# A change to a kernel

A Trainium2 kernel in raw Bass. Each change is traced through the code before it is run; then its result is given, and at the end why.

## The inputs

From the reference program:

~~~python
kernel_name = 'mk_adj_preln_d2_adj_r2_7977ea'
_drawn_inputs = setup_inputs
def setup_inputs(seed: int=0):
    np.random.seed(seed)
    _w = jnp.asarray
    def _rec_inputs():
        import jax
        import jax.numpy as jnp
        _gk = jax.random.key(seed)
        x = -0.0005207 + 1.001 * jax.random.normal(jax.random.fold_in(_gk, 1), (8192, 128), jnp.float32)
        _a = jax.random.bernoulli(jax.random.fold_in(_gk, 2), 0.000976562, (8192, 8192))
        adj = _a.astype(jnp.int32)
        return (x, adj)
    x, adj = _rec_inputs()
    def _L0_gnn_setup():
        import jax, jax.numpy as jnp
        import numpy as np
        N, D, H = (4096, 128, 128)
        KEEP_RATIO = 0.5
        TEMP = 1.0
        COS_EPS = 0.0001
        NEG = -9000000000000000.0
        def _cos_normalize(x):
            n = jnp.linalg.norm(x, axis=-1, keepdims=True)
            return x / jnp.maximum(n, COS_EPS)
        key = jax.random.key(seed)
        k1, k2, k3, k4 = jax.random.split(key, 4)
        features = jax.random.normal(k1, (N, D), dtype=jnp.float32)
        adj = jax.random.randint(k2, (N, N), 0, 2, dtype=jnp.int32)
        Wq = jax.random.normal(k3, (H, D), dtype=jnp.float32) * 0.001
        Wk = jax.random.normal(k4, (H, D), dtype=jnp.float32) * 0.001
        return {'features': features, 'adj': adj, 'Wq': Wq, 'Wk': Wk}
    _L0_gnn_all = _L0_gnn_setup()
    _L0_gnn_in = {k: v for k, v in _L0_gnn_all.items() if k in ('Wq', 'Wk')}
    del _L0_gnn_all
    def _L1_gnn_setup():
        import jax, jax.numpy as jnp
        import numpy as np
        N = 4096
        D_IN = 128
        D_OUT = 128
        NEG_INF = -9000000000000000.0
        key = jax.random.key(seed)
        k1, k2, k3, k4 = jax.random.split(key, 4)
        node_features = jax.random.normal(k1, (N, D_IN), dtype=jnp.float32)
        adjacency_matrix = jax.random.randint(k2, (N, N), 0, 2, dtype=jnp.int32)
        W = jax.random.normal(k3, (D_OUT, D_IN), dtype=jnp.float32) / np.sqrt(D_IN)
        b_W = jnp.zeros((D_OUT,), dtype=jnp.float32)
        a_vec = jax.random.normal(k4, (2 * D_OUT,), dtype=jnp.float32) / np.sqrt(2 * D_OUT)
        b_a = jnp.zeros((1,), dtype=jnp.float32)
        return {'node_features': node_features, 'adjacency_matrix': adjacency_matrix, 'W': W, 'b_W': b_W, 'a_vec': a_vec, 'b_a': b_a}
    _L1_gnn_all = _L1_gnn_setup()
    _L1_gnn_in = {k: v for k, v in _L1_gnn_all.items() if k in ('W', 'b_W', 'a_vec', 'b_a')}
    del _L1_gnn_all
    return {'x': x, 'adj': adj, 'L0_gnn_Wq': _L0_gnn_in['Wq'], 'L0_gnn_Wk': _L0_gnn_in['Wk'], 'L1_gnn_W': _L1_gnn_in['W'], 'L1_gnn_b_W': _L1_gnn_in['b_W'], 'L1_gnn_a_vec': _L1_gnn_in['a_vec'], 'L1_gnn_b_a': _L1_gnn_in['b_a']}
def setup_inputs(seed=0):
    import zlib
    import numpy as np
    out = dict(_drawn_inputs(seed))
    spreads = {'L1_gnn_b_W': (0.0, 0.1)}
    factors = {}
    for name, (base, spread) in spreads.items():
        noise = np.random.default_rng([zlib.crc32(name.encode()), seed]).standard_normal(out[name].shape)
        drawn = base * np.exp(spread * noise) if base else spread * noise
        out[name] = jnp.asarray(drawn.astype(out[name].dtype))
    for name, factor in factors.items():
        out[name] = (out[name] * factor).astype(out[name].dtype)
    return out
~~~

## The kernel

This version passes the check below. Parts that the changes do not touch are left out, as marked.

~~~python
import concourse.bass as bass
from concourse import mybir
from contextlib import ExitStack
class Chain:
    def __init__(self, eng, sem):
        self.eng, self.sem, self.at, self.n = eng, sem, 0, 0
    def __call__(self, instruction):
        self.n += 1
        instruction.then_inc(self.sem, 1)
        self.eng.wait_ge(self.sem, self.at + self.n)
    def add(self, instruction):
        self.n += 1
        instruction.then_inc(self.sem, 1)
        return self.n
    def wait(self, n):
        self.eng.wait_ge(self.sem, self.at + n)
    def loop(self, i, first, per):
        self.start, self.first, self.per = self.at + self.n, first, per
        self.at, self.n = self.start + (i - first) * per, 0
    def ended(self, end):
        assert self.n == self.per, (self.n, self.per)
        self.at, self.n = self.start + (end - self.first) * self.per, 0
def peel(eng, link, first, end, body):
    before = link.n if link else 0
# ... lines 25 to 32 left out
def adjacency_layers(nc, x, adj, wq, wk, w, b_w, a_vec, b_a, out):
    fp32, fp16, bf16, i32, fp8 = mybir.dt.float32, mybir.dt.float16, mybir.dt.bfloat16, mybir.dt.int32, mybir.dt.float8e4
    ALU, ACT, AX = mybir.AluOpType, mybir.ActivationFunctionType, mybir.AxisListType
    N, D = x.shape
    P = 128
    T = N // P
# ... lines 39 to 41 left out
    BITS, POS = 16, 8
    WORDS = N // BITS
# ... lines 44 to 48 left out
    assert HALF == 1 << POS and BITS + POS <= 24
    S, K = 24, 5
    QT, C = 8, 27
    NQ = T // QT
    SPAN = ((0, 4), (2, 8), (5, 11), (8, 14), (12, 18), (15, 21), (18, 24), (21, 27))
    GIVEN = (range(0, 4), range(4, 8), range(8, 11), range(11, 14), range(14, 18), range(18, 21), range(21, 24), range(24, 27))
    SETS = ((range(0, 2), range(2, 4)), (range(4, 6), range(6, 8)), (range(8, 11),), (range(11, 14),),
            (range(14, 16), range(16, 18)), (range(18, 21),), (range(21, 24),), (range(24, 27),))
    MOST, WIDE = 4, 6 * P
    SLOTS = K + MOST
    PAIRED = [(end - first) for first, end in SPAN]
    AT1, MASKS1 = 8, 10
    GR1, CR1 = 7, 28
    RN, ONE = D, D + 1
    ROW = D + 2
    CODE, ID, OFF, REC = D, D + S, D + S + 1, D + S + 2
    EPS, COS_EPS, LEAK, KEEP = 1e-5, 1e-4, 0.2, 0.5
    FAR = 1e38
    OUT = float(1 << 113)
    DENSE_FAR = 3e38
    RING, PIECE_BITS = 7, 4
    PIECE, PIECES = PIECE_BITS * WORDS, BITS // PIECE_BITS
    GR, CR, HR, DR = 6, 20, 8, 3
    BEHIND, LISTS = 5, 3
    LEAD = 3
    AHEAD = 2 * LEAD
    tab0 = nc.dram_tensor("tab0", (N + 1, ROW), fp32).ap()
    tab1 = nc.dram_tensor("tab1", (N + 1, ROW), fp32).ap()
    kp_tab = nc.dram_tensor("kp_tab", (N, D), fp32).ap()
    adj_t = adj.rearrange("(t p) c -> t p c", p=P)
    out_t = out.rearrange("(t p) c -> t p c", p=P)
    x_t = x.rearrange("(t p) c -> p t c", p=P)
    adj_b = adj.rearrange("(b p s) c -> b s p c", p=P, s=TB)
    out_b = out.rearrange("(b p s) c -> b s p c", p=P, s=TB)
    x_b = x.rearrange("(b p s) c -> p b s c", p=P, s=TB)
    def rows_of(tab, t, n):
        return tab[1 + t * P:1 + (t + n) * P, :].rearrange("(s p) c -> p s c", p=P)
    def block_rows_of(tab, t, n):
        b, s = divmod(t, TB)
        return tab[1 + b * TB * P:1 + (b + 1) * TB * P, :].rearrange("(p s) c -> p s c", s=TB)[:, s:s + n, :]
    ctx = ExitStack()
    with ctx:
# ... lines 91 to 94 left out
        ident, below, iota = sb("ident", [P, P]), sb("below", [P, P]), sb("iota", [P, WIDE], fp16)
        slot_at, shift = sb("slot_at", [P, S]), sb("shift", [P, QT])
        ones16 = sb("ones16", [1, P], bf16)
        word_at = sb("word_at", [1, WORDS], bf16)
        fold = sb("fold", [P, BITS, P], bf16)
# ... lines 100 to 117 left out
        flag, st = sb("flag", [1, 1], i32), sb("st", [P, 8])
        A_W = RING * PIECE + T * REC + (GR * K + CR) * ROW + CR * REC
        arena = sb("arena", [P, A_W])
        pos = [0]
        def take(n):
            pos[0] += n
            assert pos[0] <= A_W
            return arena[:, pos[0] - n:pos[0]]
        ring = [take(PIECE) for _ in range(RING)]
# ... lines 127 to 136 left out
        assert pos[0] <= g_at + (GR * K + CR) * ROW
# ... lines 138 to 152 left out
        lnv, root0, newton, eps = sb("lnv", [P, 2]), sb("root0", [P, 2]), sb("newton", [P, 2]), sb("eps", [P, 1])
        eps_kept = sb("eps_kept", [P, 1])
        deviation, norm = [sb(f"deviation{p}", [P, TB]) for p in range(4)], [sb(f"norm{p}", [P, 2 * TB]) for p in range(2)]
        norm2, rnorm = [sb(f"norm2{p}", [P, 2 * TB]) for p in range(2)], [sb(f"rnorm{p}", [P, 2 * TB]) for p in range(4)]
        den = [sb(f"den{p}", [P, 1]) for p in range(2)]
        top = sb("top", [P, 2, 2, TOP])
        keys = sb("keys", [P, 2, HALF])
        edge_row = R[0][0:1, 0:2 * ROW].rearrange("p (a c) -> p a c", a=2)
        FLAT = 4 * TOP
        keyi, wi = sb("keyi", [P, FLAT], i32), sb("wi", [P, FLAT], i32)
        wpos = sb("wpos", [P, 2, 2 * TOP])
        left = [sb(f"left{r}", [P, FLAT])[:, :] for r in range(ROUNDS)]
        tbit = [sb(f"tbit{r}", [P, FLAT], i32) for r in range(ROUNDS - 1)]
        expo = [sb(f"expo{r}", [P, 2, 2 * TOP], i32) for r in range(ROUNDS - 1)]
        expo.append(keyi[:, :].rearrange("p (a s) -> p a s", a=2))
        cand = sb("cand", [P, 2, ROUNDS, 2 * TOP])
        got = sb("got", [P, 2, S])
        own_fix = sb("own_fix", [P, 2])
        sel, hit = sb("sel", [P, MOST]), sb("hit", [P, MOST, S])
        ps = [ctx.enter_context(nc.psum_tensor(f"ps{i}", [P, 512], fp32))[:, :] for i in range(8)]
        keys_ps = ps[0:2]
        pv_ps, E_ps, second_ps, off_ps = ps[2:4], ps[4:6], ps[6], ps[7]
        off0_ps = ps[2]
        def spread(a, n):
            return a.unsqueeze(2).to_broadcast([P, a.shape[1], n])
        def repeat(a, n):
            return a.unsqueeze(1).to_broadcast([P, n, a.shape[1]])
        s_w, s_const, s_cpool, s_cdve = sem("weights_loaded"), sem("constants_made"), sem("pool_chain"), sem("const_chain")
        s_wt, s_edge, s_edged = sem("weights_multiplied"), sem("edge_rows_stored"), sem("edge_rows_made")
        s_asum, s_wcopied = sem("avec_summed"), sem("weights_copied")
        s_x = [sem(f"x_loaded_{b}") for b in range(8)]
        s_adj = [sem(f"adj_loaded_{r}") for r in range(RING)]
        s_piece = sem("piece_folded")
        def load_piece(sp, m):
            t, f = m // PIECES, m % PIECES
            sp.dma_start(ring_i[m % RING], adj_b[t // TB, t % TB, :, f * PIECE:(f + 1) * PIECE]).then_inc(s_adj[m % RING], 16)
        def loads_sync(sp):
            def load_x(b):
                sp.dma_start(res[:, 8 * b:8 * b + 8, :].rearrange("p (b s) c -> p b s c", s=TB),
                             x_b[:, 2 * b:2 * b + 2, :, :]).then_inc(s_x[b], 16)
            load_x(0)
            for k, m in enumerate((wq, wk, w)):
                sp.dma_start(wraw[:, k * D:(k + 1) * D], m).then_inc(s_w, 16)
# ... lines 196 to 202 left out
            for m in range(RING):
# ... lines 204 to 209 left out
        def constants_gpsimd(pool):
            link = Chain(pool, s_cpool)
            link(nc.gpsimd.memset(ident[:, :], 0.0))
            nc.gpsimd.affine_select(out=ident[:, :], in_=ident[:, :], compare_op=ALU.not_equal,
                                    fill=1.0, base=0, pattern=[[-1, P]], channel_multiplier=1).then_inc(s_const, 1)
            nc.gpsimd.memset(column[:, :], 1.0).then_inc(s_const, 1)
            nc.gpsimd.memset(ones16[:, :], 1.0).then_inc(s_const, 1)
            nc.gpsimd.iota(word_at[:, :], [[0, 2], [1, HALF]], base=0, channel_multiplier=0,
# ... lines 218 to 234 left out
        def weights_tensor(pe):
            pe.wait_ge(s_const, 2)
            pe.wait_ge(s_w, 128)
            nc.tensor.transpose(ps[3][:, 0:D], wraw[:, 0:D], ident[:, :])
            nc.tensor.transpose(ps[3][:, D:2 * D], wraw[:, D:2 * D], ident[:, :])
            nc.tensor.matmul(ps[3][:, 2 * D:3 * D], wraw[:, D:2 * D], wraw[:, 0:D], start=True, stop=True).then_inc(s_wt, 1)
            nc.tensor.transpose(ps[7][:, 0:D], wraw[:, 2 * D:3 * D], ident[:, :])
            nc.tensor.matmul(ps[7][:, D:D + 2], wraw[:, 2 * D:3 * D], avec[:, :], start=True, stop=True)
            nc.tensor.matmul(ps[7][:, 2 * D:3 * D], column[0:1, 0:1].to_broadcast([1, P]), brow[0:1, 0:D], start=True, stop=True)
            pe.wait_ge(s_asum, 1)
            nc.tensor.matmul(ps[7][:, 3 * D:3 * D + 1], bcol[:, 0:1].to_broadcast([P, P]), asum[:, :], start=True, stop=False)
            nc.tensor.matmul(ps[7][:, 3 * D:3 * D + 1], column[0:1, 0:1].to_broadcast([1, P]), brow[0:1, D:D + 1], start=False,
                             stop=True).then_inc(s_wt, 1)
        def constants_vector(dve, link):
# ... lines 249 to 261 left out
            for b in range(BITS):
                nc.vector.tensor_scalar(fold[:, b, :], ident[:, :], float(1 << (POS + b + ONE8)), None,
                                        ALU.mult).then_inc(s_cdve, 1)
        MADE = 2 + HR + 2 + QT + BITS
        def weights_vector(dve):
# ... lines 267 to 269 left out
            nc.vector.tensor_scalar(proj[:, 0:2 * D], ps[3][:, 0:2 * D], 1.0 / KEEP, None, ALU.mult).then_inc(s_wcopied, 1)
            nc.vector.tensor_scalar(proj[:, 2 * D:3 * D], ps[3][:, 2 * D:3 * D], KEEP ** -2, None,
                                    ALU.mult).then_inc(s_wcopied, 1)
            dve.wait_ge(s_wt, 2)
            nc.vector.tensor_copy(wa[:, :], ps[7][:, 0:ROW]).then_inc(s_wcopied, 1)
            nc.vector.tensor_copy(bias[:, :], ps[7][:, 2 * D:3 * D]).then_inc(s_wcopied, 1)
            nc.vector.tensor_copy(c0[:, :], ps[7][:, 3 * D:3 * D + 1]).then_inc(s_wcopied, 1)
        COPIED = 5
        class Second:
# ... lines 279 to 318 left out
            def tensor_tr(self, pe, i):
# ... lines 320 to 322 left out
                for p in range(2):
                    last = nc.tensor.transpose(second_ps[:, p * D:(p + 1) * D], h2[:, p, :], ident[:, :])
                last.then_inc(self.tr, 1)
            def scalar_hT(self, act, i):
# ... lines 327 to 329 left out
                nc.scalar.activation(hT2[:, :], second_ps[:, 0:2 * D], ACT.Copy,
                                     accum_out=hsum[:, i:i + 1]).then_inc(self.hT, 1)
            def tensor_pr(self, pe, i):
                pe.wait_ge(self.hT, i + 1)
                for p in range(2):
                    last = nc.tensor.matmul(second_ps[:, p * 256:p * 256 + ROW], hT2[:, p * D:(p + 1) * D], wa[:, :],
                                            start=True, stop=True)
                last.then_inc(self.pr, 1)
            def scalar_rows(self, act, i):
# ... lines 339 to 341 left out
                got_ps = second_ps.rearrange("p (s c) -> p s c", s=2)
# ... lines 343 to 353 left out
        s_free, s_n, s_off = sem("keys_free"), sem("spill_counts"), sem("spill_offsets")
# ... lines 355 to 360 left out
        s_ch0, s_flagT, s_flag, s_miss = sem("l0_chain"), sem("flag_transposed"), sem("flag_set"), sem("flag_columns")
# ... lines 362 to 368 left out
        assert pos[0] <= RING * PIECE
# ... lines 370 to 374 left out
        assert pos[0] - g_at <= (GR * K + CR) * ROW + CR * REC
        negm, share = sb("negm", [P, 2]), sb("share", [P, 2])
        T_ps, WT_ps, out_ps = (ps[0], ps[1], ps[6], ps[7]), ps[2:4], ps[4:6]
        on_diag = [prod[p][:, 0:MOST, :] for p in range(2)]
        mean_ps = ps[5]
# ... lines 380 to 452 left out
        def lists_tensor(pe):
# ... lines 454 to 464 left out
            def transposes(t):
# ... lines 466 to 469 left out
                for c in range(n):
                    last = nc.tensor.transpose(WT_ps[c // 4][:, c % 4 * P:(c % 4 + 1) * P],
                                               sc[p][:, K + c * P:K + (c + 1) * P], ident[:, :])
# ... lines 473 to 491 left out
        def lists_scalar(act):
# ... lines 493 to 503 left out
            def own_weights(t):
# ... lines 505 to 511 left out
                for s in range(K):
                    last = nc.scalar.activation(diag[p][:, s, :], ident[:, :], ACT.Copy, scale=sc[p][:, s:s + 1])
# ... lines 514 to 523 left out
        def lists_vector(dve):
            link = Chain(dve, s_ch1)
            def spread_scores(t):
                h, u = divmod(t, QT)
                dve.wait_ge(s_gs[u], 16 * len(GIVEN[u]) * (h + 1))
                for a, b, e in on_ring(t):
                    nc.vector.tensor_tensor(on_diag[t % 2][:, a:b, :], repeat(ident[:, :], b - a),
# ... lines 531 to 546 left out
            nc.vector.tensor_reduce(hmean[:, :], hsum[:, :], AX.X, ALU.add).then_inc(s_hm, 1)
# ... lines 548 to 551 left out
            for t in range(T):
# ... lines 553 to 561 left out
                for a, b, bank, at in window(t):
                    nc.vector.scalar_tensor_tensor(out=sc[p][:, K + a * P:K + b * P], in0=T_ps[bank][:, at * P:(at + b - a) * P],
# ... lines 564 to 571 left out
                link(nc.vector.tensor_reduce(negm[:, p:p + 1], whole, AX.X, ALU.max))
# ... lines 573 to 589 left out
        class Dense:
# ... lines 591 to 631 left out
            def tensor(self, pe):
                pe.wait_ge(self.row, 16 if self.over else NL)
                for c in range(CH):
                    if c >= 2:
                        pe.wait_ge(self.wide, c - 1)
                    if self.over:
                        last = nc.tensor.matmul(ps[c % 2], column[0:1, 0:1].to_broadcast([1, P]), e_d[0:1, c * 512:(c + 1) * 512], start=True, stop=True)
                    else:
                        for s in range(4):
                            last = nc.tensor.transpose(ps[c % 2][:, s * P:(s + 1) * P], e_t[:, 4 * c + s, :], ident[:, :])
# ... lines 642 to 644 left out
                def tile(t, first):
                    if not self.over:
                        pe.wait_ge(self.own, 16 * (t + 1))
                        nc.tensor.transpose(ps[7][:, 0:P], own_d, ident[:, :]).then_inc(self.k_ps, 1)
                        pe.wait_ge(self.kT, t + 1)
                        for c in range(CH):
                            if not first or c >= 4:
                                pe.wait_ge(self.exp, CH * t + c - 3)
                            nc.tensor.matmul(ps[c % 4], kT, wide[:, c * 512:(c + 1) * 512], start=True,
# ... lines 654 to 656 left out
                    def add_up(c):
                        pe.wait_ge(self.blocks_sb, CH * t + c + 1)
                        for s in range(4):
                            last = nc.tensor.matmul(ps[6][:, 0:D], pT[c % 2][:, s * P:(s + 1) * P], feat[:, 4 * c + s, 0:D],
                                                    start=c == 0 and s == 0, stop=c == CH - 1 and s == 3)
                        last.then_inc(self.summed, 1)
                    for c in range(CH):
                        pe.wait_ge(self.masked, t + 1 if self.over else CH * t + c + 1)
                        for s in range(4):
                            a = c * 512 + s * P
                            last = nc.tensor.transpose(ps[4 + c % 2][:, s * P:(s + 1) * P], e_d[:, a:a + P], ident[:, :])
# ... lines 668 to 673 left out
            def scalar(self, act):
                def tile(t, first):
                    if self.over:
                        act.wait_ge(self.scores, t + 1)
                        nc.scalar.activation(e_d, e_d, ACT.Exp, bias=st[:, 1:2], accum_out=st[:, 4:5]).then_inc(self.masked, 1)
                    else:
                        for c in range(CH):
# ... lines 681 to 683 left out
                            nc.scalar.activation(e_c[c % 2], ps[c % 4], ACT.Exp).then_inc(self.exp, 1)
                    for c in range(CH):
# ... lines 686 to 688 left out
                        nc.scalar.copy(pT[c % 2], ps[4 + c % 2]).then_inc(self.blocks_sb, 1)
                peel(act, None, 0, T, tile)
                act.wait_ge(self.rows, T)
            def vector(self, dve):
# ... lines 693 to 699 left out
                for c in range(CH):
                    dve.wait_ge(self.wide_ps, c + 1)
                    nc.vector.tensor_copy(wide[:, c * 512:(c + 1) * 512], ps[c % 2]).then_inc(self.wide, 1)
# ... lines 703 to 705 left out
                top_s, far, den_d, none, keep = (st[:, c:c + 1] for c in (0, 1, 4, 5, 6))
                def row(a, t):
                    return a[:, bass.ds(t, 1), 0:D].rearrange("p o c -> p (o c)")
                def first_layer(t, first):
                    dve.wait_ge(self.k_ps, t + 1)
                    nc.vector.tensor_copy(kT, ps[7][:, 0:P]).then_inc(self.kT, 1)
# ... lines 712 to 717 left out
                    link(nc.vector.tensor_reduce(den_d, e_d, AX.X, ALU.add))
# ... lines 719 to 725 left out
                    nc.vector.scalar_tensor_tensor(out=row(res, t), in0=ps[6][:, 0:D], scalar=den_d, in1=row(res, t),
                                                   op0=ALU.mult, op1=ALU.add).then_inc(self.rows, 1)
                def second_layer(t, first):
# ... lines 729 to 734 left out
                    link(nc.vector.tensor_reduce(top_s, e_d, AX.X, ALU.max))
# ... lines 736 to 742 left out
                    nc.vector.scalar_tensor_tensor(out=out_d, in0=ps[6][:, 0:D], scalar=den_d, in1=row(res, t),
# ... lines 744 to 776 left out
        def either(eng, rows, lists):
            eng.wait_ge(s_flag, 1)
            with eng.If(eng.value_load(flag[0:1, 0:1], min_val=0, max_val=N) > 0):
                rows(eng)
                eng.nop()
            with eng.Else():
                lists(eng)
                eng.nop()
        early = [1, 3, 4, 6, 8, 10, 12]
        assert len(early) == AHEAD + 1 and early[-1] < NB - 1
        LAGS = ((12, 8), (24, 7), (36, 6), (48, 5), (T, 4))
        def lag(t):
            return next(n for end, n in LAGS if t < end)
        late = (AHEAD, AHEAD + 1)
        scanned = {t - lag(t): t for t in range(AHEAD + 2, T)}
        decoded = {-1: LEAD, **{2 * i + 1 - lag(2 * i): i for i in range(LEAD + 1, PAIRS)}}
        soon = {i for i in range(LEAD + 1, PAIRS) if lag(2 * i) == 4}
        compacted = {t + 1: i for t, i in decoded.items() if i not in soon}
        placed = {t + 1: i for t, i in compacted.items()}
        placed_soon = {t + 1: i for t, i in decoded.items() if i in soon}
        assert scanned[0] == AHEAD + 2 and len(scanned) == T - AHEAD - 2
        assert all(t <= 2 * i - 2 for at in (placed, placed_soon) for t, i in at.items())
        with nc.Block() as block:
            @block.sync
            def _(sp):
                loads_sync(sp)
                for m in range(RING, PIECES * T):
                    sp.wait_ge(s_piece, m - RING + 1)
                    load_piece(sp, m)
                sp.wait_ge(s_edge, 32)
                either(sp, rows_sync, lists_sync)
            @block.gpsimd
            def _(pool):
                def residuals(b):
                    four = slice(TB * b, TB * b + TB)
                    pool.wait_ge(s_rows, b + 1)
                    pool.wait_ge(s_kc, b + 1)
                    rk = rnorm[b % 4][:, :].rearrange("p (s a) -> p s a", a=2)[:, :, 1]
                    nc.gpsimd.tensor_tensor(owner[:, four, 0:D], owner[:, four, 0:D], spread(rk, D), ALU.mult).then_inc(s_kp, 1)
                    nc.gpsimd.tensor_tensor(res[:, four, :], res[:, four, :], hst[b % HR][:, :, 0:D], ALU.add).then_inc(s_res0, 1)
                constants_gpsimd(pool)
                for b in range(NB):
# ... lines 819 to 849 left out
            def _(pe):
                def transposes(b):
# ... lines 852 to 854 left out
                    for s in range(TB):
                        last = nc.tensor.transpose(ps[2 + 4 * (b % 2)][:, s * D:(s + 1) * D], hst[b % HR][:, s, 0:D],
                                                   ident[:, :])
                    last.then_inc(s_tr, 1)
                def project(b):
                    pe.wait_ge(s_hT, b + 1)
                    if b == 0:
                        pe.wait_ge(s_wcopied, COPIED)
                    for f in range(2):
                        if b >= 1:
                            pe.wait_ge(s_sq, 2 * (b - 1) + f + 1)
                        for s in range(2):
                            last = nc.tensor.matmul(ps[4 + f][:, s * 256:(s + 1) * 256], hT[b % 2][:, 2 * f + s, :],
                                                    proj[:, 0:2 * D], start=True, stop=True)
                        last.then_inc(s_qk, 1)
                    if b >= 2:
                        pe.wait_ge(s_kc, b - 1)
                    for s in range(TB):
                        last = nc.tensor.matmul(ps[3 + 4 * (b % 2)][:, s * D:(s + 1) * D], hT[b % 2][:, s, :],
                                                proj[:, 2 * D:3 * D], start=True, stop=True)
                    last.then_inc(s_k, 1)
                def folds(t, first=0, end=PIECES):
                    if first == 0:
                        if t >= 2:
                            pe.wait_ge(s_free, t - 1)
                        nc.tensor.matmul(keys_ps[t % 2], ones16[:, :], word_at[:, :], start=True, stop=False)
                    for f in range(first, end):
                        m = PIECES * t + f
                        pe.wait_ge(s_adj[m % RING], 16 * (m // RING + 1))
                        for b in range(PIECE_BITS):
                            last = nc.tensor.matmul(keys_ps[t % 2], fold[:, PIECE_BITS * f + b, :],
                                                    ring8[m % RING][:, b * WORDS:(b + 1) * WORDS],
                                                    start=False, stop=PIECE_BITS * f + b == BITS - 1)
                        last.then_inc(s_piece, 1)
                def offsets(to, i):
                    q, u = i // (QT // 2), 2 * (i % (QT // 2))
                    pe.wait_ge(s_n, i + 1)
                    nc.tensor.matmul(to, below[:, :], spill[:, q, 1 + u:3 + u], start=True, stop=False)
                    nc.tensor.matmul(to, column[:, 0:1].to_broadcast([P, P]), spilled_to[:, q, u:u + 2],
                                     start=False, stop=True).then_inc(s_off, 1)
                def owners(t):
                    v = t + (t % QT < QT - 1)
                    pe.wait_ge(s_R, 3 * v + 3)
                    pe.wait_ge(s_kp, v // TB + 1)
                    for g, chunks in enumerate(SETS[t % QT], sets(t)):
                        if g >= 2:
                            pe.wait_ge(s_Eev, g - 1)
                        for k, c in enumerate(chunks):
                            of = [w for w in (t, t + 1) if w <= v and c in range(*SPAN[w % QT])]
                            for w in of:
                                at = c - SPAN[w % QT][0]
                                last = nc.tensor.matmul(E_ps[g % 2][:, k * REC:(k + 1) * REC], R[w % 2][:, at * P:(at + 1) * P],
                                                        owner[:, w, :], start=w == of[0], stop=w == of[-1])
                        last.then_inc(s_E, 1)
                def weighted(t):
# ... lines 910 to 914 left out
                    for j in range(n):
                        v, s, e = shared(t, SPAN[t % QT][0] + j)
                        nc.tensor.matmul(pv_ps[p][:, 0:ROW], W[p][j], Gc[:, e, :], start=j == 0, stop=False)
                    for s in range(K):
                        last = nc.tensor.matmul(pv_ps[p][:, 0:ROW], diag[t % DR][:, s, :], G[q][:, s, :], start=False,
                                                stop=s == K - 1)
                    last.then_inc(s_pv, 1)
                def weighted_last(t):
                    p, q, n = t % 2, t % GR, PAIRED[t % QT]
                    pe.wait_ge(s_W, paired(t + 1))
                    pe.wait_ge(s_fin, t - 1)
                    for j in range(n):
                        v, s, e = shared(t, SPAN[t % QT][0] + j)
                        nc.tensor.matmul(pv_ps[p][:, 0:ROW], W[p][j], Gc[:, e, :], start=j == 0, stop=False)
                    for part, (a, b) in enumerate(((0, 3), (3, K))):
                        pe.wait_ge(s_dg, t + 1 + part)
                        for s in range(a, b):
                            last = nc.tensor.matmul(pv_ps[p][:, 0:ROW], diag[t % DR][:, s, :], G[q][:, s, :], start=False,
                                                    stop=s == K - 1)
                    last.then_inc(s_pv, 1)
                def offsets_after(i):
                    if i > LEAD:
                        pe.wait_ge(s_took, i)
                    offsets(off_ps[:, 0:2], i)
                weights_tensor(pe)
                transposes(0)
                for b in range(NB):
                    if b + 1 < NB:
                        transposes(b + 1)
                    if b in early:
                        if b == early[0]:
                            pe.wait_ge(s_cdve, MADE)
                            pe.wait_ge(s_const, CONSTANTS)
                        folds(early.index(b))
                    if b == NB - 1:
                        for i in range(LEAD):
                            offsets(off0_ps[:, 2 * i:2 * i + 2], i)
                    project(b)
                folds(late[1])
                pe.wait_ge(s_sq, 2 * NB)
                pe.wait_ge(s_kc, NB)
                for t in range(-1, T):
                    if t in (0, 1):
                        folds(AHEAD + 2 + t)
                    if t in placed_soon:
                        offsets_after(placed_soon[t])
                    scan = scanned.get(t + 1, 0)
                    if scan >= AHEAD + 4:
                        folds(scan, 0, PIECES // 2)
                    if t >= 4:
                        weighted(t - 4)
                    if t in compacted:
                        offsets_after(compacted[t])
                    if t % 2 and t >= 9:
                        second.tensor_tr(pe, (t - 9) // 2)
                    if t % 2 == 0 and t >= 10:
                        second.tensor_pr(pe, (t - 10) // 2)
                    if scan >= AHEAD + 4:
                        folds(scan, PIECES // 2, PIECES)
                    if t + 1 < T:
                        owners(t + 1)
                pe.wait_ge(s_miss, 1)
                nc.tensor.matmul(keys_ps[0][0:1, 0:P], st[:, 4:5], ident[:, :], start=True, stop=True).then_inc(s_flagT, 1)
                weighted(T - 4)
                second.tensor_pr(pe, PAIRS - 5)
                second.tensor_tr(pe, PAIRS - 4)
                weighted(T - 3)
                second.tensor_pr(pe, PAIRS - 4)
                weighted(T - 2)
                second.tensor_tr(pe, PAIRS - 3)
                second.tensor_pr(pe, PAIRS - 3)
                weighted_last(T - 1)
                for i in (PAIRS - 2, PAIRS - 1):
                    second.tensor_tr(pe, i)
                    second.tensor_pr(pe, i)
                either(pe, rows_tensor, lists_tensor)
            @block.scalar
            def _(act):
                def relu(b):
                    act.wait_ge(s_ln, b + 1)
                    if b >= HR:
                        act.wait_ge(s_tst[b % HR], 16 * (b // HR))
# ... lines 997 to 1002 left out
                def copy_hT(b):
# ... lines 1004 to 1006 left out
                    nc.scalar.copy(hT[b % 2], ps[2 + 4 * (b % 2)].rearrange("p (s c) -> p s c", s=TB)).then_inc(s_hT, 1)
                def squares(b):
                    for f in range(2):
# ... lines 1010 to 1012 left out
                        nc.scalar.activation(qksq[b % 2][:, 4 * f:4 * f + 4, :],
                                             ps[4 + f].rearrange("p (s c) -> p s c", s=4), ACT.Square).then_inc(s_sq, 1)
                def copy_keys(b):
                    act.wait_ge(s_k, b + 1)
                    nc.scalar.copy(owner[:, TB * b:TB * b + TB, 0:D],
                                   ps[3 + 4 * (b % 2)].rearrange("p (s c) -> p s c", s=TB)).then_inc(s_kc, 1)
# ... lines 1019 to 1032 left out
                def copy_owners(t):
                    if t >= BEHIND:
                        act.wait_ge(s_W, paired(t - BEHIND + 1))
                    for g, chunks in enumerate(SETS[t % QT], sets(t)):
                        act.wait_ge(s_E, g + 1)
                        n, e = len(chunks), (C * (t // QT) + chunks[0]) % CR
                        of = E_ps[g % 2][:, 0:n * REC].rearrange("p (s c) -> p s c", s=n)
# ... lines 1040 to 1068 left out
                def diags(t):
# ... lines 1070 to 1072 left out
                    for s in range(K):
                        last = nc.scalar.activation(diag[t % DR][:, s, :], ident[:, :], ACT.Copy, scale=weight[t % 4][:, s:s + 1])
# ... lines 1075 to 1141 left out
                def last_exps(t, first, end, had, n):
                    act.wait_ge(s_red, red(t) + had)
# ... lines 1144 to 1147 left out
                def last_diags(t, first, end, n):
                    act.wait_ge(s_ex, t + n)
                    act.wait_ge(s_pv, t - DR + 1)
                    for s in range(first, end):
                        last = nc.scalar.activation(diag[t % DR][:, s, :], ident[:, :], ACT.Copy, scale=weight[t % 4][:, s:s + 1])
# ... lines 1153 to 1181 left out
            def _(dve):
# ... lines 1183 to 1200 left out
                                                   in1=rstd_all[:, four], op0=ALU.mult, op1=ALU.mult).then_inc(s_ln, 1)
                def norms(b):
                    dve.wait_ge(s_sq, 2 * b + 2)
                    if b >= 2:
                        dve.wait_ge(s_nrm, b - 1)
                    nc.vector.tensor_reduce(norm2[b % 2][:, :], qksq[b % 2], AX.X, ALU.add).then_inc(s_n2, 1)
                def rows(b):
                    dve.wait_ge(s_nrm, b + 1)
                    if b >= 4:
                        dve.wait_ge(s_kp, b - 3)
                    link(nc.vector.tensor_scalar(rnorm[b % 4][:, :], norm[b % 2][:, :], COS_EPS, None, ALU.max))
                    link(nc.vector.reciprocal(rnorm[b % 4][:, :], rnorm[b % 4][:, :]))
                    rn = rnorm[b % 4][:, :].rearrange("p (s a) -> p s a", a=2)
                    nc.vector.tensor_copy(hst[b % HR][:, :, RN], rn[:, :, 0]).then_inc(s_rows, 1)
                def extract(t):
                    p = t % 2
                    if t == 0:
                        dve.wait_ge(s_cdve, MADE)
                        dve.wait_ge(s_const, CONSTANTS)
                    halves = keys_ps[p].rearrange("p (h c) -> p h c", h=2)
                    dve.wait_ge(s_piece, PIECES * (t + 1))
                    a = link.add(nc.vector.max(top[:, p, 0, 0:8], halves[:, 0, :]))
                    b = link.add(nc.vector.max(top[:, p, 1, 0:8], halves[:, 1, :]))
                    link.wait(a)
                    a = link.add(nc.vector.match_replace(keys[:, 0, :], top[:, p, 0, 0:8], halves[:, 0, :], -1.0))
                    link.wait(b)
                    nc.vector.match_replace(keys[:, 1, :], top[:, p, 1, 0:8], halves[:, 1, :], -1.0).then_inc(s_free, 1)
                    link.wait(a)
                    link.add(nc.vector.max(top[:, p, 0, 8:16], keys[:, 0, :]))
                    dve.wait_ge(s_free, t + 1)
                    link(nc.vector.max(top[:, p, 1, 8:16], keys[:, 1, :]))
                def decode(i):
                    flat = top[:, :, :, :].rearrange("p a h s -> p (a h s)")
                    link.add(nc.vector.tensor_tensor(last16[:, :, :], last16[:, :, :], top[:, :, :, TOP - 1], ALU.max))
                    link(nc.vector.tensor_copy(keyi[:, :], flat))
                    link(nc.vector.tensor_scalar(wi[:, :], keyi[:, :], HALF - 1, None, ALU.bitwise_and))
                    sub = link.add(nc.vector.tensor_tensor(left[0], flat, wi[:, :], ALU.subtract))
                    place = link.add(nc.vector.tensor_tensor(
                        wpos[:, :, :].rearrange("p a s -> p (a s)"), wi[:, :],
# ... lines 1240 to 1259 left out
                def compact(i):
# ... lines 1261 to 1278 left out
                    link(nc.vector.tensor_reduce(cnt_all[:, two], got[:, :, :], AX.X, ALU.add))
# ... lines 1280 to 1294 left out
                def offsets(of, i):
                    two = slice(2 * i, 2 * i + 2)
                    dve.wait_ge(s_off, i + 1)
                    link(nc.vector.tensor_copy(owner[:, two, OFF], of))
                    nc.vector.tensor_tensor(middle[:, two], middle[:, two], of, ALU.subtract).then_inc(s_took, 1)
                def select(t):
# ... lines 1301 to 1313 left out
                    nc.vector.tensor_reduce(idx_shared[:, h, c:c + n], hit[:, 0:n, :], AX.X, ALU.max).then_inc(s_idx, 1)
# ... lines 1315 to 1325 left out
                def spill_products(t):
                    p, q = t % 2, t % GR
                    dve.wait_ge(s_g[1][t % LISTS], spilled(t))
                    for a, b, e in runs(t):
                        nc.vector.tensor_tensor(prod[p][:, K + a:K + b, :], Gc[:, e:e + b - a, 0:D], Ec[:, e:e + b - a, 0:D],
                                                ALU.mult).then_inc(s_prod, 1)
# ... lines 1332 to 1340 left out
                def finish(t):
                    p = t % 2
                    dve.wait_ge(s_pv, t + 1)
                    link(nc.vector.reciprocal(den[p][:, :], pv_ps[p][:, ONE:ONE + 1]))
                    nc.vector.scalar_tensor_tensor(out=res[:, t, :], in0=pv_ps[p][:, 0:D], scalar=den[p][:, :],
# ... lines 1346 to 1357 left out
                for b in range(NB + 3):
# ... lines 1359 to 1364 left out
                    if b + 3 < NB:
                        stats(b + 3)
                    if b - 1 in early[0:AHEAD]:
                        t = early.index(b - 1)
                        extract(t)
                        if t % 2:
                            decode(t // 2)
                            compact(t // 2)
                    if b == NB:
                        link.wait(link.n)
                        dve.wait_ge(s_off, LEAD)
                        for i in range(LEAD):
                            offsets(off0_ps[:, 2 * i:2 * i + 2], i)
                for t in range(-1, T):
                    if t % 2 == 0 and t >= 8:
                        second.vector_stats(dve, link, (t - 8) // 2)
                    if t >= 3:
                        spill_weights(t - 3)
                    if t >= 1:
                        own_products(t - 1)
                        spill_products(t - 1)
                    if t >= 0:
                        select(t)
                    for at in (placed, placed_soon):
                        if t in at:
                            offsets(off_ps[:, 0:2], at[t])
                    if t in compacted:
                        compact(compacted[t])
                    if t in scanned:
                        extract(scanned[t])
                    if t == -1:
                        extract(late[0])
                        extract(late[1])
                    if t >= 5:
                        finish(t - 5)
                    if t in decoded:
                        decode(decoded[t])
                        if decoded[t] in soon:
                            compact(decoded[t])
                    if t == T - 2:
                        link.wait(link.n)
                        link.add(nc.vector.tensor_reduce(st[:, 0:1], last16[:, :, :].rearrange("p a b -> p (a b)"), AX.X, ALU.max))
                        link.add(nc.vector.tensor_reduce(st[:, 1:2], owner[:, :, CODE + S - 1], AX.X, ALU.max))
                        link.add(nc.vector.tensor_reduce(st[:, 2:3], rest_bits[:, :], AX.X, ALU.max))
                        starts = owner[:, :, OFF].rearrange("p (q u) -> p q u", u=QT)
                        link(nc.vector.tensor_tensor(ends, starts, spill[:, :, 1:1 + QT], ALU.add))
                        for u in range(QT):
                            link.add(nc.vector.tensor_reduce(checks[:, 3 + u:4 + u], ends[:, :, u], AX.X, ALU.max))
                            link.add(nc.vector.tensor_reduce(checks[:, 3 + QT + u:4 + QT + u], starts[:, :, u], AX.X, ALU.min))
# ... lines 1414 to 1419 left out
                        for c, bound in enumerate((float(HALF) - 1, 0.0, 0.0)):
                            link(nc.vector.tensor_scalar(checks[:, c:c + 1], st[:, c:c + 1], bound, None, ALU.is_gt))
                        nc.vector.tensor_reduce(st[:, 4:5], checks[:, :], AX.X, ALU.max).then_inc(s_miss, 1)
                        link.add(nc.vector.tensor_scalar(none_all[:, :], cnt_all[:, :], 0.0, None, ALU.is_equal))
                        link(nc.vector.tensor_scalar(some_all[:, :], cnt_all[:, :], 0.0, None, ALU.is_gt))
                def last_own_products(t, first, end, landed, n):
                    dve.wait_ge(landed, n)
                    nc.vector.tensor_tensor(prod[t % 2][:, first:end, :], G[t % GR][:, first:end, 0:D],
                                            repeat(owner[:, t, 0:D], end - first), ALU.mult).then_inc(s_prod, 1)
                second.vector_stats(dve, link, PAIRS - 4)
                spill_weights(T - 3)
                finish(T - 5)
                dve.wait_ge(s_red, red(T - 2))
                spill_products(T - 1)
                spill_weights(T - 2)
                last_own_products(T - 1, 0, 3, s_g[0][(T - 1) % GR], go_before[(T - 1) % GR])
                finish(T - 4)
                second.vector_stats(dve, link, PAIRS - 3)
                last_own_products(T - 1, 3, K, s_last, 32)
                finish(T - 3)
                spill_weights(T - 1)
                finish(T - 2)
                second.vector_stats(dve, link, PAIRS - 2)
                finish(T - 1)
                dve.wait_ge(s_flagT, 1)
                nc.vector.tensor_reduce(flag[:, :], keys_ps[0][0:1, 0:P], AX.X, ALU.max).then_inc(s_flag, 1)
                second.vector_stats(dve, link, PAIRS - 1)
                either(dve, rows_vector, lists_vector)
_INS = ['x', 'adj', 'L0_gnn_Wq', 'L0_gnn_Wk', 'L1_gnn_W', 'L1_gnn_b_W', 'L1_gnn_a_vec', 'L1_gnn_b_a']
_OUTS = [((8192, 128), 'float32')]
def kernel(**inputs):
    import numpy as _np
    import concourse.bacc as _bacc
    from concourse import mybir as _mybir
    from concourse.bass_utils import run_bass_kernel_spmd as _run
    nc = _bacc.Bacc("TRN2", target_bir_lowering=False, num_devices=1, dynamic_dma_scratch_size=4096)
    arrays, args = {}, []
    for name in _INS:
        a = _np.ascontiguousarray(inputs[name])
        arrays[f"in_{name}_dram"] = a
        args.append(nc.dram_tensor(f"in_{name}_dram", a.shape, _mybir.dt.from_np(a.dtype), kind="ExternalInput").ap())
    for i, (shape, dtype) in enumerate(_OUTS):
        dt = _mybir.dt.from_np(_np.dtype(dtype))
        args.append(nc.dram_tensor(f"out_{i}_dram", shape, dt, kind="ExternalOutput").ap())
    adjacency_layers(nc, *args)
    r = _run(nc, [arrays], core_ids=[0])
    return r.results[0]["out_0_dram"]
~~~

## The check

Each version is built for the chip and then run in the instruction-level simulator with its race detector on. The run must end, and the outputs must be finite and agree with the reference within bounds. A version can fail by a data race, a semaphore race, a deadlock, NaN or inf, wrong values, a read of memory that it has not written, or a refusal by the build. The simulator fills memory that was never written with NaN and refuses most reads of bytes that still belong to an earlier tile.

## Change 1, to the kernel above

~~~diff
--- before.py
+++ after.py
@@ -170,9 +170,12 @@
         own_fix = sb("own_fix", [P, 2])
         sel, hit = sb("sel", [P, MOST]), sb("hit", [P, MOST, S])
         ps = [ctx.enter_context(nc.psum_tensor(f"ps{i}", [P, 512], fp32))[:, :] for i in range(8)]
-        keys_ps = ps[0:2]
-        pv_ps, E_ps, second_ps, off_ps = ps[2:4], ps[4:6], ps[6], ps[7]
+        pv_ps, E_ps, second_ps, off_ps = ps[2:4], ps[4:6], ps[6], ps[6][:, 400:402]
         off0_ps = ps[2]
+        def keys_of(t):
+            return ps[t % 2] if t < AHEAD + 2 else ps[(0, 1, 7)[t % 3]]
+        def keys_before(t):
+            return t - 1 if t < AHEAD + 2 else t - 2
         def spread(a, n):
             return a.unsqueeze(2).to_broadcast([P, a.shape[1], n])
         def repeat(a, n):
@@ -796,6 +799,16 @@
         placed_soon = {t + 1: i for t, i in decoded.items() if i in soon}
         assert scanned[0] == AHEAD + 2 and len(scanned) == T - AHEAD - 2
         assert all(t <= 2 * i - 2 for at in (placed, placed_soon) for t, i in at.items())
+        first_turn = min(t - 1 for t, v in scanned.items() if v >= AHEAD + 4)
+        last_turn = max(scanned) - 1
+        idle = [t for t in range(first_turn, last_turn) if t + 1 not in scanned]
+        folded_by = {first_turn - 1: PIECES * (AHEAD + 4)}
+        for a, b in zip([first_turn, *idle], [*idle, last_turn + 1]):
+            had, due = folded_by[a - 1], PIECES * (scanned[b] + 1)
+            for t in range(a, b):
+                folded_by[t] = had + -((had - due) * (t - a + 1) // (b - a))
+        assert all(folded_by[t - 1] >= PIECES * (v + 1) for t, v in scanned.items() if v >= AHEAD + 4)
+        assert folded_by[last_turn] == PIECES * T
         with nc.Block() as block:
             @block.sync
             def _(sp):
@@ -876,13 +889,13 @@
                 def folds(t, first=0, end=PIECES):
                     if first == 0:
                         if t >= 2:
-                            pe.wait_ge(s_free, t - 1)
-                        nc.tensor.matmul(keys_ps[t % 2], ones16[:, :], word_at[:, :], start=True, stop=False)
+                            pe.wait_ge(s_free, keys_before(t))
+                        nc.tensor.matmul(keys_of(t), ones16[:, :], word_at[:, :], start=True, stop=False)
                     for f in range(first, end):
                         m = PIECES * t + f
                         pe.wait_ge(s_adj[m % RING], 16 * (m // RING + 1))
                         for b in range(PIECE_BITS):
-                            last = nc.tensor.matmul(keys_ps[t % 2], fold[:, PIECE_BITS * f + b, :],
+                            last = nc.tensor.matmul(keys_of(t), fold[:, PIECE_BITS * f + b, :],
                                                     ring8[m % RING][:, b * WORDS:(b + 1) * WORDS],
                                                     start=False, stop=PIECE_BITS * f + b == BITS - 1)
                         last.then_inc(s_piece, 1)
@@ -935,7 +948,7 @@
                 def offsets_after(i):
                     if i > LEAD:
                         pe.wait_ge(s_took, i)
-                    offsets(off_ps[:, 0:2], i)
+                    offsets(off_ps, i)
                 weights_tensor(pe)
                 transposes(0)
                 for b in range(NB):
@@ -958,9 +971,10 @@
                         folds(AHEAD + 2 + t)
                     if t in placed_soon:
                         offsets_after(placed_soon[t])
-                    scan = scanned.get(t + 1, 0)
-                    if scan >= AHEAD + 4:
-                        folds(scan, 0, PIECES // 2)
+                    had, due = folded_by.get(t - 1, 0), folded_by.get(t, 0)
+                    half = (had + due) // 2
+                    for m in range(had, half):
+                        folds(m // PIECES, m % PIECES, m % PIECES + 1)
                     if t >= 4:
                         weighted(t - 4)
                     if t in compacted:
@@ -969,12 +983,12 @@
                         second.tensor_tr(pe, (t - 9) // 2)
                     if t % 2 == 0 and t >= 10:
                         second.tensor_pr(pe, (t - 10) // 2)
-                    if scan >= AHEAD + 4:
-                        folds(scan, PIECES // 2, PIECES)
+                    for m in range(half, due):
+                        folds(m // PIECES, m % PIECES, m % PIECES + 1)
                     if t + 1 < T:
                         owners(t + 1)
                 pe.wait_ge(s_miss, 1)
-                nc.tensor.matmul(keys_ps[0][0:1, 0:P], st[:, 4:5], ident[:, :], start=True, stop=True).then_inc(s_flagT, 1)
+                nc.tensor.matmul(ps[0][0:1, 0:P], st[:, 4:5], ident[:, :], start=True, stop=True).then_inc(s_flagT, 1)
                 weighted(T - 4)
                 second.tensor_pr(pe, PAIRS - 5)
                 second.tensor_tr(pe, PAIRS - 4)
@@ -1217,7 +1231,7 @@
                     if t == 0:
                         dve.wait_ge(s_cdve, MADE)
                         dve.wait_ge(s_const, CONSTANTS)
-                    halves = keys_ps[p].rearrange("p (h c) -> p h c", h=2)
+                    halves = keys_of(t).rearrange("p (h c) -> p h c", h=2)
                     dve.wait_ge(s_piece, PIECES * (t + 1))
                     a = link.add(nc.vector.max(top[:, p, 0, 0:8], halves[:, 0, :]))
                     b = link.add(nc.vector.max(top[:, p, 1, 0:8], halves[:, 1, :]))
@@ -1382,12 +1396,13 @@
                         spill_weights(t - 3)
                     if t >= 1:
                         own_products(t - 1)
-                        spill_products(t - 1)
                     if t >= 0:
                         select(t)
+                    if t >= 1:
+                        spill_products(t - 1)
                     for at in (placed, placed_soon):
                         if t in at:
-                            offsets(off_ps[:, 0:2], at[t])
+                            offsets(off_ps, at[t])
                     if t in compacted:
                         compact(compacted[t])
                     if t in scanned:
@@ -1442,7 +1457,7 @@
                 second.vector_stats(dve, link, PAIRS - 2)
                 finish(T - 1)
                 dve.wait_ge(s_flagT, 1)
-                nc.vector.tensor_reduce(flag[:, :], keys_ps[0][0:1, 0:P], AX.X, ALU.max).then_inc(s_flag, 1)
+                nc.vector.tensor_reduce(flag[:, :], ps[0][0:1, 0:P], AX.X, ALU.max).then_inc(s_flag, 1)
                 second.vector_stats(dve, link, PAIRS - 1)
                 either(dve, rows_vector, lists_vector)
 _INS = ['x', 'adj', 'L0_gnn_Wq', 'L0_gnn_Wk', 'L1_gnn_W', 'L1_gnn_b_W', 'L1_gnn_a_vec', 'L1_gnn_b_a']
~~~

### Trace

1. The hunks, in order.
- PSUM names: `keys_ps` goes. `off_ps` moves from `ps[7]` to `ps[6][:, 400:402]`, the bank of `second_ps`. `keys_of(t)` gives banks 0/1 for t < 8 and `ps[(0, 1, 7)[t % 3]]` after. `keys_before(t)` is the `s_free` count.
- Schedule: `first_turn`, `last_turn`, `idle`, `folded_by` and two asserts.
- `folds`: waits on `s_free` at `keys_before(t)` and writes `keys_of(t)`.
- `offsets_after`: writes the new `off_ps`.
- PE loop: pieces are folded one at a time over `had..half` and `half..due`.
- Flag matmul: `ps[0]`, the same bank as before.
- `extract`: reads `keys_of(t)`.
- Vector loop: `spill_products(t - 1)` moves after `select(t)`; `offsets` reads the new `off_ps`.
- Flag reduce: `ps[0]`, the same bank.

2. Constants. T = 64, PIECES = 4, LEAD = 3, AHEAD = 6, PAIRS = 32 (pairs of tiles). `scanned` maps t − lag(t) to t: 8..11 at turns 0..3, 12..23 at 5..16, 24..35 at 18..29, 36..47 at 31..42, 48..63 at 44..59. So `first_turn` = 1 (tile 10 at turn 2), `last_turn` = 58, `idle` = [3, 16, 29, 42], `folded_by[0]` = 40.

3. Do the asserts hold?
- Segment a=1, b=3: due = 4·12 = 48, so `folded_by` is 44, 48.
- Segment a=3, b=16: due = 4·24 = 96, 48 pieces over 13 turns, rounded up: turn 3 gives 52, turn 4 gives 56, turn 5 gives 60, turn 15 gives 96. Turn 5 scans tile 12 and needs `folded_by[4]` ≥ 52; it is 56. With k = t − 3, the test is ceil(48k/13) ≥ 4(k − 1), which holds up to k = 13, where both sides are 48.
- The next two segments repeat this shape and end at 144 and 192.
- Last segment a=42, b=59: due = 256, 64 pieces over 17 turns; ceil(64k/17) ≥ 4(k − 1) ends at 64 = 64.
- `folded_by[58]` = 256 = PIECES·T. The build passes both asserts.

4. Edge turns of the PE loop. At t = −1, had = due = 0. At t = 0, had = `folded_by.get(-1, 0)` = 0 and due = `folded_by[0]` = 40, so half = 20. The loops run `range(0, 20)` and `range(20, 40)`. The entry 40 was meant as a base value, but turn 0 reads it as `due`. Pieces 0..39 (tiles 0..9) are folded a second time, apart from pieces 36..39, which are folded here first and again by `folds(9)` at t = 1. At t = 59, had = 256, due = 0, half = 128: `range(256, 128)` and `range(128, 0)` are both empty.

5. What precedes the repeat? Before the loop PE has folded tiles 0..6 (`early`) and tile 7 (`late[1]`), so `s_piece` reaches 32. At t = 0, `folds(AHEAD + 2 + t)` folds tile 8 into `keys_of(8)` = `ps[(0,1,7)[2]]` = `ps[7]`, after `s_free` ≥ 6 and after `pe.wait_ge(s_kc, NB)`, which orders it behind the last `copy_keys` read of bank 7. `s_piece` reaches 36.

6. The repeat, piece 0: `folds(0, 0, 1)`. Since `t >= 2` is false, there is no `s_free` wait. The matmul `keys_of(0), ones16, word_at, start=True` writes all of `ps[0]`. Bank 0 holds tile 6's keys, since `keys_of(6)` = `ps[0]`. Has the vector engine finished reading them?
- `early[0:AHEAD]` covers extracts 0..5 only. Their `match_replace(...).then_inc(s_free, 1)` bring `s_free` to 6.
- `extract(late[0])`, tile 6, runs at vector turn t = −1 and reads `ps[0]` with `max` and `match_replace`. It raises `s_free` to 7.
- PE's last `s_free` wait is `keys_before(8)` = 6, which extract 5 meets. In the old code `folds(8)` waited for t − 1 = 7; that wait was lowered because tile 8 now has bank 7.
- PE's other waits in between are `owners(0)` at turn −1 (`s_R`, `s_kp`) and possibly `offsets_after`. `placed_soon` starts only where lag(2i) = 4, near turn 46. The lines that increment `s_R` are left out. v = 1 needs `owner` offsets of pair 0, written at `b == NB`, before extract 6. No printed line ties these to extract 6.

The PE write of bank 0 and the vector reads of tile 6 in bank 0 are therefore unordered on the printed lines. The Trainium skill, PSUM — Partial Sum Buffer, states that a TensorE write with a VectorE read on one bank and quadrant is a collision.

7. The same piece on the ring. `pe.wait_ge(s_adj[0], 16)` was met long ago. Slot 0 has been loaded with pieces 0, 7, …, 35. SP runs `sp.wait_ge(s_piece, m - RING + 1)`, so piece 42 needs `s_piece` ≥ 36. The last matmul of `folds(8)` supplies exactly that. SP then issues the DMA of piece 42 into `ring_i[0]`, while PE's repeated matmuls read `ring8[0]`. PE does not wait for `s_adj[0]` ≥ 112, and SP waits on nothing after the 36th increment. DMA write and PE read are unordered on every schedule. Each further repeat raises `s_piece` and releases another load into a slot that PE reads again under a stale wait. This race rests wholly on printed lines.

8. Later effects. Repeated tile 1 overwrites `ps[1]` with no wait, against `extract(late[1])`. `s_piece` runs 40 ahead, so `dve.wait_ge(s_piece, PIECES * (t + 1))` passes too early and keys are wrong. All waits in the repeat are already met up to tile 8; tile 9 needs `s_free` ≥ 7 from vector turn −1. No hang arises before the race.

9. Steady rotation. Tile t ≥ 10 reuses the bank of t − 3, and `s_free` ≥ t − 2 means extracts 0..t−3 are done. For tile 9 (bank 0, tile 6) the wait is 7; for tile 10 (bank 1, tile 7) it is 8. The rotation itself is ordered.

10. `off_ps` in bank 6. Columns 400:402 lie clear of `second_ps` writes at 0:256, 0:130 and 256:386. The bank is shared, though. `offsets_after` waits only on `s_took`, and the vector `offsets` on `s_off`. From turn 9 on, `second.tensor_tr` writes bank 6 and `scalar_hT` reads it, so PE's offsets write can meet a ScalarE read of the same bank. Several of the `second` waits are left out. The two-matmul group is issued back to back, and its `start=True` clears no open group. This conflict is possible but comes after turn 0.

11. Moving `spill_products` behind `select`. It keeps `dve.wait_ge(s_g[1][t % LISTS], spilled(t))` and its `s_prod` order after `own_products`. It reads `Gc` and `Ec` for tile t − 1, not the indices `select(t)` writes. The inner lines of `select` are left out.

12. Weighing. The build should succeed. At PE turn 0 the base entry 40 causes forty extra piece folds. The first of them reads ring slot 0 against the DMA of piece 42 on every schedule, and writes bank 0 against extract 6 with no printed order. The bank 6 sharing is later and only possible; early `s_piece` waits and wrong values follow the race. The forecast is a data race at turn 0.

Verdict before the run: it fails with a data race (chance of passing: 2 in 100).

### Result

The version failed with a data race.

~~~text
PsumBankConflict: PSUM bank conflict (core 0): PE WRITE(ps0) and the earlier DVE READ(ps0) both use PSUM bank 0, partitions 0-31, and nothing orders them: the earlier instruction is DVE instruction #424 and engine PE is only synchronized with DVE instructions through #420.
Prior Instruction I-16761 : DVE MatchReplace wait:S[l0_chain]>=252 out=[dt.float32@keys_set+256:[[512, 128], [1, 256]]] in=[dt.float32@top_set+16:[[64, 128], [1, 8]], dt.float32@ps0_set+256:[[512, 128], [1, 256]]] imm_value=-1.0  update:S[keys_free]++1
Current Instruction I-4961 :  PE Matmult out=[dt.float32@ps0_set:[[512, 128], [1, 512]]] in=[dt.bfloat16@word_at_set:[[512, 1], [1, 512]], dt.bfloat16@ones16_set:[[128, 1], [1, 128]]] start_tensor_calc=True stop_tensor_calc=False tile_size=(32, 128) tile_position=(0, 0) 
~~~

## Trying a fix

Steps 4 and 6: I-4961 is the turn-0 `folds(0, 0, 1)`; I-16761, DVE #424, is a `match_replace` of extract 6, beyond #420. `due` must ignore the base entry. Step 10's shared bank 6 likewise lacks ordering, so offsets move to the `pv_ps` banks, which `weighted` and `finish` order.

~~~diff
--- before.py
+++ after.py
@@ -171,5 +171,7 @@
         sel, hit = sb("sel", [P, MOST]), sb("hit", [P, MOST, S])
         ps = [ctx.enter_context(nc.psum_tensor(f"ps{i}", [P, 512], fp32))[:, :] for i in range(8)]
-        pv_ps, E_ps, second_ps, off_ps = ps[2:4], ps[4:6], ps[6], ps[6][:, 400:402]
+        pv_ps, E_ps, second_ps = ps[2:4], ps[4:6], ps[6]
+        def off_of(t):
+            return pv_ps[(max(t, 4) + 1) % 2][:, 400:402]
         off0_ps = ps[2]
         def keys_of(t):
@@ -946,8 +948,7 @@
                                                     stop=s == K - 1)
                     last.then_inc(s_pv, 1)
-                def offsets_after(i):
-                    if i > LEAD:
-                        pe.wait_ge(s_took, i)
-                    offsets(off_ps, i)
+                def offsets_after(i, to):
+                    pe.wait_ge(s_took, i)
+                    offsets(to, i)
                 weights_tensor(pe)
                 transposes(0)
@@ -971,6 +972,6 @@
                         folds(AHEAD + 2 + t)
                     if t in placed_soon:
-                        offsets_after(placed_soon[t])
-                    had, due = folded_by.get(t - 1, 0), folded_by.get(t, 0)
+                        offsets_after(placed_soon[t], off_of(t))
+                    had, due = folded_by.get(t - 1, 0), folded_by.get(t, 0) if t >= first_turn else 0
                     half = (had + due) // 2
                     for m in range(had, half):
@@ -979,5 +980,5 @@
                         weighted(t - 4)
                     if t in compacted:
-                        offsets_after(compacted[t])
+                        offsets_after(compacted[t], off_of(t + 1))
                     if t % 2 and t >= 9:
                         second.tensor_tr(pe, (t - 9) // 2)
@@ -1403,5 +1404,5 @@
                     for at in (placed, placed_soon):
                         if t in at:
-                            offsets(off_ps, at[t])
+                            offsets(off_of(t), at[t])
                     if t in compacted:
                         compact(compacted[t])
~~~

Turn 0 folds only tile 8, and turn 1's `had` is still piece 40. Each later offsets write follows the latest `weighted` in its bank, and the vector engine reads it before the `finish` that frees that bank; the first two use bank 3 before `weighted(1)`. The risks are the left-out wait in `weighted`, likely on `s_fin`, and the left-out waits in `select`, which now runs before `spill_products`. The printed counts close, so a pass is likelier than not. Chance of passing: 79 in 100.

The patched version passed the check.

The run confirms the patch as a whole, in the simulator and not on a chip. Ignoring the base entry at turn 0 cures the fault and keeps the three key banks and the spread folds. The patch also gives up bank 6 as the place of the offsets. "Step 10's shared bank 6 likewise lacks ordering" was a guess at left-out `second` waits. Neither that move nor the added `s_took` wait for offsets 3 was tested alone.

## Why change 1 failed

The deciding rule is in the Trainium skill, PSUM — Partial Sum Buffer: two engines on one bank and quadrant need an order. By that page an overlap on a chip raises a collision error and spoils the reads. Before the change, `if scan >= AHEAD + 4` let no tile be folded twice, and `folds(8)` waited for `s_free` at 7 before its write of bank 0.

The trace in hindsight. Steps 4 and 6 decided it. Step 6 rested on the left-out `s_R` lines; the message settles that they do not order PE behind that read. Its list of PE's other waits is incomplete: `s_sq` and `s_kc` are waited on before the loop, and `folds(8)` waits on `s_adj`. By the message, none of them orders PE behind that read either.

Step 7 is false in "rests wholly on printed lines": the definitions of `ring_i` and `ring8` are left out. Its counts, 36 and 112, hold. Step 12 leaned on that ring race, yet the seeding matmul of bank 0 is issued before any repeated ring read and is the one reported. Step 10 is false in "`offsets_after` waits only on `s_took`": the `offsets` that it calls also runs `pe.wait_ge(s_n, i + 1)`. No run tested the bank 6 doubt, since the patched version moves the offsets away; the ring race goes with the repeat.

To carry over. When a loop takes its work range from a table through `.get(t - 1, 0)` and `.get(t, 0)`, run by hand the turn whose key holds the base entry and the turn after the last key. Where a PSUM rotation lowers a bank-free wait, list every later PE write to the bank that the old count covered.
